# A change to a kernel

A Trainium2 kernel in Tile for eight cores. Each change is traced through the code before it is run; then its result is given, and at the end why.

## The inputs

From the reference program:

~~~python
kernel_name = 'mk_vit_tower_cls_d1_tok_img1024_r4_31c033'
~~~

The reference program's inputs, by name, type and shape, before any split over the cores:

~~~text
x: bfloat16 [64, 3, 96, 96]
cls_tok: bfloat16 [1, 1, 256]
L0_tok_W: bfloat16 [256, 768]
L0_tok_b: bfloat16 [256]
L0_tok_pos_embd: bfloat16 [1, 36, 256]
L0_attn_Wq: bfloat16 [256, 256]
L0_attn_Wk: bfloat16 [256, 256]
L0_attn_Wv: bfloat16 [256, 256]
L0_attn_Wo: bfloat16 [256, 256]
L0_ffn_gate_w: bfloat16 [16, 256]
L0_ffn_gate_bias: bfloat16 [16]
L0_ffn_w1: bfloat16 [16, 128, 256]
L0_ffn_w2: bfloat16 [16, 256, 128]
L0_ffn_w3: bfloat16 [16, 128, 256]
L0_ffn_ws1: bfloat16 [128, 256]
L0_ffn_ws2: bfloat16 [256, 128]
L0_ffn_ws3: bfloat16 [128, 256]
~~~

## The kernel

This version passes the check below.

~~~python
from contextlib import ExitStack
from concourse import bass, mybir
from concourse.replica_groups import get_cc_xor_peer_info
BF = mybir.dt.bfloat16
F32 = mybir.dt.float32
ALU = mybir.AluOpType
ACTF = mybir.ActivationFunctionType
AX = mybir.AxisListType
ET = mybir.EngineType
TILES = [(0, 3), (3, 3), (6, 2)]
ROWS = [(0, 40), (40, 128), (168, 128)]
BIG = 1.0e30
def input_shard_spec():
    e = ("core_a", "core_b", "hbm")
    return {
        "x": (e, None, None, None),
        "L0_ffn_w1": (e, None, None),
        "L0_ffn_w2": (e, None, None),
        "L0_ffn_w3": (e, None, None),
    }
def kernel(tc, ins, outs):
    nc = tc.nc
    ins = {k: v[tuple(slice(None) for _ in v.shape)] for k, v in ins.items()}
    out = outs[0][:, :, :]
    x = ins["x"]
    PE, V, S, G = nc.tensor, nc.vector, nc.scalar, nc.gpsimd
    with ExitStack() as ctx:
        const = ctx.enter_context(tc.tile_pool(name="const", bufs=1))
        work = ctx.enter_context(tc.tile_pool(name="work", bufs=2))
        small = ctx.enter_context(tc.tile_pool(name="small", bufs=6))
        hpool = ctx.enter_context(tc.tile_pool(name="hp", bufs=17))
        dpool = ctx.enter_context(tc.tile_pool(name="dram", bufs=1, space=bass.MemoryType.DRAM))
        psh = ctx.enter_context(tc.psum_pool(name="psh", bufs=1))
        psb = ctx.enter_context(tc.psum_pool(name="psb", bufs=1))
        turns, order = [0], [0, 1, 2, 3, 4]
        def ps(shape, dt=F32, bank=None):
            if bank is None:
                bank = order[turns[0] % 5]
                turns[0] += 1
            return psb.tile(shape, dt, name=f"b{bank}", tag=f"b{bank}")
        def f32(t):
            names = "abcde"[:len(t.shape) - 1]
            return t.rearrange(f"p {' '.join(names)} -> p ({' '.join(names)})").bitcast(F32)
        xs = const.tile([96, 3, 768], BF, name="xs")
        W_sb = const.tile([128, 2, 768], BF, name="W_sb")
        Wt_ = ins["L0_tok_W"].rearrange("(a p) d -> p a d", p=128)
        def load_x(c):
            nc.sync.dma_start(out=xs[:, c, :], in_=x[:, c].rearrange("b (r h) w -> b r (h w)", h=8))
        def load_W(k0, k1):
            nc.sync.dma_start(out=W_sb[:, :, k0 * 128:k1 * 128], in_=Wt_[:, :, k0 * 128:k1 * 128])
        load_x(0)
        load_x(1)
        load_W(0, 2)
        load_x(2)
        load_W(2, 4)
        load_W(4, 6)
        w13 = const.tile([128, 2, 2, 256], BF, name="w13")
        w2n = const.tile([128, 2, 2, 128], BF, name="w2n")
        nc.sync.dma_start(out=w13[:, 0], in_=ins["L0_ffn_w1"].rearrange("e i d -> i e d"))
        nc.sync.dma_start(out=w13[:, 1], in_=ins["L0_ffn_w3"].rearrange("e i d -> i e d"))
        nc.sync.dma_start(out=w2n[:], in_=ins["L0_ffn_w2"].rearrange("e (a p) i -> p e a i", p=128))
        wz = const.tile([128, 256], BF, name="wz")
        V.memset(wz[:], 0.0)
        zt = const.tile([128, 1], F32, name="zt")
        V.memset(zt[:], 0.0)
        posb = const.tile([128, 256], BF, name="posb")
        V.memset(posb[:], 0.0)
        nc.sync.dma_start(out=posb[0:1, :], in_=ins["cls_tok"][0])
        nc.sync.dma_start(out=posb[1:37, :], in_=ins["L0_tok_pos_embd"][0])
        nc.sync.dma_start(out=posb[37:38, :], in_=ins["L0_tok_b"].unsqueeze(0))
        Wq = const.tile([128, 2, 256], BF, name="Wq")
        Wk = const.tile([128, 2, 256], BF, name="Wk")
        Wv = const.tile([128, 2, 256], BF, name="Wv")
        Wo = const.tile([128, 2, 256], BF, name="Wo")
        for t, n in ((Wk, "Wk"), (Wq, "Wq"), (Wv, "Wv"), (Wo, "Wo")):
            nc.sync.dma_start(out=t[:], in_=ins["L0_attn_" + n].rearrange("(a p) d -> p a d", p=128))
        gw = const.tile([16, 256], BF, name="gw")
        nc.sync.dma_start(out=gw[:], in_=ins["L0_ffn_gate_w"])
        gbias = const.tile([128, 16], BF, name="gbias")
        nc.sync.dma_start(out=gbias[:], in_=ins["L0_ffn_gate_bias"].partition_broadcast(128))
        ws13 = const.tile([128, 2, 256], BF, name="ws13")
        ws2 = const.tile([128, 2, 128], BF, name="ws2")
        nc.sync.dma_start(out=ws13[:, 0], in_=ins["L0_ffn_ws1"])
        nc.sync.dma_start(out=ws13[:, 1], in_=ins["L0_ffn_ws3"])
        ident = const.tile([128, 128], BF, name="ident")
        G.memset(f32(ident[:]), 0.0)
        G.affine_select(out=ident[:], in_=ident[:], compare_op=ALU.not_equal, fill=1.0,
                        base=0, pattern=[[-1, 128]], channel_multiplier=1)
        nident = const.tile([128, 128], BF, name="nident")
        G.memset(f32(nident[:]), 0.0)
        G.affine_select(out=nident[:], in_=nident[:], compare_op=ALU.not_equal, fill=-1.0,
                        base=0, pattern=[[-1, 128]], channel_multiplier=1)
        sel_t = const.tile([128, 296], BF, name="sel")
        G.memset(sel_t[:].bitcast(F32), 0.0)
        sel = sel_t[:].rearrange("p (b n) -> p b n", n=37)
        G.affine_select(out=sel, in_=sel, compare_op=ALU.not_equal, fill=1.0,
                        base=-37, pattern=[[0, 8], [0, 37]], channel_multiplier=1)
        G.memset(sel[:, :, 0:1], 0.0)
        for r in (0, 64):
            G.affine_select(out=sel, in_=sel, compare_op=ALU.not_equal, fill=1.0,
                            base=-r, pattern=[[0, 8], [-1, 37]], channel_multiplier=1)
        patchT = const.tile([128, 6, 8, 37], BF, name="patchT")
        G.memset(patchT[:, :, :, 0:1], 0.0)
        mhalf = const.tile([128, 1], F32, name="mhalf")
        G.memset(mhalf[:], -0.5)
        hm = const.tile([128, 8], F32, name="hm")
        G.memset(hm[:], 1.0)
        G.affine_select(out=hm[:], in_=hm[:], compare_op=ALU.is_ge, fill=0.0,
                        base=0, pattern=[[-16, 8]], channel_multiplier=1)
        G.affine_select(out=hm[:], in_=hm[:], compare_op=ALU.is_ge, fill=0.0,
                        base=15, pattern=[[16, 8]], channel_multiplier=-1)
        hm4 = const.tile([128, 4], F32, name="hm4")
        G.tensor_tensor(out=hm4[:], in0=hm[:, 0:4], in1=hm[:, 4:8], op=ALU.add)
        cmask = const.tile([128, 37], BF, name="cmask")
        G.memset(cmask[:], 0.0)
        for r in (0, 64):
            G.affine_select(out=cmask[r:r + 64], in_=cmask[r:r + 64], compare_op=ALU.is_ge, fill=-BIG,
                            base=0, pattern=[[-1, 37]], channel_multiplier=1)
        pexp = []
        for T in range(3):
            t = const.tile([111, 18, 37], BF, name=f"pexp{T}")
            G.memset(t[:, 16:18, :], 0.0)
            pexp.append(t)
        qz = const.tile([128, 2, 8 * 148], BF, name="qz")
        V.memset(qz[:], 0.0)
        ptz = [const.tile([111, 6, 462], BF, name=f"ptz{T}") for T in range(3)]
        for T in range(2):
            S.copy(out=ptz[T][:, :, :350].bitcast(F32), in_=zt[:111].unsqueeze(2).broadcast_to([111, 6, 175]))
        vexp_t = const.tile([111, 8 * 306], BF, name="vexp")
        vexp = vexp_t[:].rearrange("p (b r g d) -> p b r g d", b=8, r=3, g=6)
        vsb = const.tile([128, 3, 3, 6, 17], BF, name="vsb")
        vdram = dpool.tile([296, 3, 6, 17], BF, name="vdram")
        gb05 = const.tile([128, 16], F32, name="gb05")
        comb = const.tile([128, 160], BF, name="comb")
        G.memset(comb[:, 48:160], 0.0)
        yts = const.tile([128, 2, 128], BF, name="yts")
        G.memset(yts[:], 0.0)
        mv2 = const.tile([128, 2, 2], F32, name="mv2")
        rs2 = const.tile([128, 2], F32, name="rs2")
        gs8 = const.tile([128, 3, 8], F32, name="gs8")
        ob = const.tile([128, 3, 256], BF, name="ob")
        oall = const.tile([128, 3, 7, 256], BF, name="oall")
        G.memset(ptz[2][:, :, :240].bitcast(F32), 0.0)
        G.memset(vexp_t[:].bitcast(F32), 0.0)
        G.memset(vsb[:, :, :, 5, 0:16], 0.0)
        G.memset(vsb[:, :, :, :, 16], 1.0)
        G.memset(gs8[:], -BIG)
        def filler(n, rhs, K, bank=None):
            if n:
                fill = ps([128, 256], F32, bank)
                for _ in range(n):
                    PE.matmul(fill[:], lhsT=wz[:K, 0:128], rhs=rhs, start=True, stop=True, skip_group_check=True)
        filler(11, wz[:], 128)
        xsv = xs[:].rearrange("p j (ph wp pw) -> p j wp ph pw", ph=8, wp=6)
        xg = const.tile([96, 3, 6, 8, 16], BF, name="xg")
        for j in range(3):
            V.tensor_copy(out=xg[:, j], in_=xsv[:, j])
        pT4 = patchT[:].rearrange("p (c u) b n -> p c u b n", u=2)
        pTf = patchT[:].rearrange("p k b n -> p k (b n)")
        sel_f = sel_t[:]
        WT = const.tile([128, 6, 2, 128], BF, name="WT")
        WTf = WT[:].rearrange("p k a e -> p k (a e)")
        gT = const.tile([128, 2, 16], BF, name="gT")
        wmine = const.tile([128, 2, 6, 128], BF, name="wmine")
        h_ps, spare = [], []
        with tc.manual_schedule(engines={ET.PE, ET.Activation, ET.DVE}):
            Vc, Sc = V.tensor_copy, S.copy
            def patches(c, *parts):
                n = 6 // len(parts)
                for i, (bank, copy) in enumerate(parts):
                    p = ps([128, n, 8, 6, 2], BF, bank)
                    pf = p[:].rearrange("p w b h u -> p w (b h u)")
                    for w in range(n):
                        PE.transpose(pf[:, w], xg[:, c, i * n + w].rearrange("p a b -> p (a b)"), ident[0:96, 0:96])
                    dst = pT4[:, c, :, :, 1:37].rearrange("p u b (h w) -> p w b h u", w=6)
                    copy(out=dst[:, i * n:(i + 1) * n], in_=p[:])
            def weights(c, bank, copy):
                p = ps([128, 2, 2, 128], BF, bank)
                for k in range(2):
                    for a in range(2):
                        PE.transpose(p[:, k, a, :], W_sb[:, a, (2 * c + k) * 128:(2 * c + k + 1) * 128], ident[:])
                copy(out=WT[:, 2 * c:2 * c + 2], in_=p[:])
            patches(0, (0, Sc))
            filler(1, wz[:], 128, 4)
            patches(1, (1, Sc))
            weights(0, 4, Vc)
            patches(2, (2, Sc), (3, Sc))
            weights(1, 0, Vc)
            weights(2, 1, Vc)
            def own_weights(e, p, lo, hi):
                for k in range(lo, hi):
                    m, a = divmod(k, 2)
                    PE.transpose(p[:, k], w13[:, m, e, a * 128:(a + 1) * 128] if m < 2 else w2n[:, e, a, :], ident[:])
            own0 = ps([128, 6, 128], BF, 4)
            for T in range(3):
                t = psh.tile([128, 512], F32, name=f"h{T}", tag=f"h{T}")
                h_ps.append(t[:, 0:256])
                spare.append(t[:, 256:512])
            def embed(T, lo, hi):
                t0 = ROWS[T][0]
                for k in range(lo, hi):
                    PE.matmul(h_ps[T], lhsT=pTf[:, k, t0:t0 + 128], rhs=WTf[:, k, :], start=(k == 0), stop=False)
                if hi == 6:
                    PE.matmul(h_ps[T], lhsT=sel_f[:, t0:t0 + 128], rhs=posb[:], start=False, stop=True)
            embed(0, 0, 2)
            own_weights(0, own0, 0, 4)
            embed(0, 2, 4)
            embed(1, 0, 2)
            embed(0, 4, 6)
            own_weights(0, own0, 4, 6)
            S.copy(out=wmine[:, 0], in_=own0[:])
            embed(1, 2, 6)
            embed(2, 0, 6)
            p = ps([128, 2, 16], BF, 3)
            for a in range(2):
                PE.transpose(p[:, a], gw[:, a * 128:(a + 1) * 128], ident[:16, :16])
            S.copy(out=gT[:], in_=p[:])
            own1 = ps([128, 6, 128], BF, 2)
            own_weights(1, own1, 0, 6)
            filler(3, WT[:, 0].rearrange("p a e -> p (a e)"), 128)
        walls = [const.tile([128, 8, 768], BF, name=f"wall{e}") for e in range(2)]
        def broadcast(e):
            with tc.collective(replica_groups=[list(range(8))], shared_outs=[walls[e][:]], sems=1) as cc:
                inc = cc.remote_dma_broadcast_einops(walls[e][:], wmine[:, e].rearrange("p s i -> p (s i)"),
                                                     remote_sem=cc.sems[0], repeat="R p f -> S p R f")
                cc.wait_inc(cc.sems[0], inc, acquire=[walls[e][:]])
        broadcast(0)
        xnT = const.tile([128, 2, 296], BF, name="xnT")
        x2T = const.tile([128, 2, 296], BF, name="x2T")
        kT = const.tile([128, 2, 296], BF, name="kT")
        oT = const.tile([128, 2, 296], BF, name="oT")
        kexp = const.tile([128, 2, 4, 296], BF, name="kexp")
        sts, mvs, rss, nbs, xcs, xns = {}, {}, {}, {}, {}, {}
        sps, mxs, qps, os_, rcs, ons = {}, {}, {}, {}, {}, {}
        def span(T):
            b0, ni = TILES[T]
            return b0, ni, ni * 37, b0 * 37
        def rows(T):
            return ROWS[T]
        def stats(T):
            stats_a(T)
            stats_b(T)
        def stats_a(T):
            P = 128
            st = small.tile([128, 6], F32, name="st")
            V.bn_stats(out=st[:P], in_=h_ps[T][:P, :])
            sts[T] = st
        def stats_b(T):
            stats_c(T)
            stats_d(T)
        def stats_c(T):
            P, st = 128, sts[T]
            mv = small.tile([128, 2], F32, name="mv")
            V.bn_aggr(out=mv[:P], in_=st[:P])
            mvs[T] = mv
        def stats_d(T):
            P, mv = 128, mvs[T]
            rs = small.tile([128, 1], F32, name="rs")
            V.tensor_scalar(out=mv[:P, 1:2], in0=mv[:P, 1:2], scalar1=1e-5, scalar2=None, op0=ALU.add)
            G.tensor_tensor(out=rs[:P], in0=mv[:P, 1:2], in1=mhalf[:P], op=ALU.pow)
            rss[T] = rs
        def negmean(T, eng=V):
            P = 128
            nb = small.tile([128, 1], F32, name="nb")
            eng.tensor_scalar(out=nb[:P], in0=mvs[T][:P, 0:1], scalar1=rss[T][:P], scalar2=-1.0, op0=ALU.mult, op1=ALU.mult)
            nbs[T] = nb
        def norm(T, act=False):
            P = 128
            xn = work.tile([128, 256], BF, name="xn", bufs=3)
            if act:
                S.activation(out=xn[:P], in_=h_ps[T][:P, :], func=ACTF.Identity, scale=rss[T][:P], bias=nbs[T][:P])
            else:
                V.tensor_scalar(out=xn[:P], in0=h_ps[T][:P, :], scalar1=mvs[T][:P, 0:1], scalar2=rss[T][:P],
                                op0=ALU.subtract, op1=ALU.mult)
            xns[T] = xn
        def center(T, act=False):
            P = 128
            xc = work.tile([128, 256], F32, name="xc", bufs=2)
            if act:
                nb = small.tile([128, 1], F32, name="nb")
                V.tensor_scalar(out=nb[:P], in0=mvs[T][:P, 0:1], scalar1=-1.0, scalar2=None, op0=ALU.mult)
                S.activation(out=xc[:P], in_=h_ps[T][:P, :], func=ACTF.Identity, bias=nb[:P])
            else:
                V.tensor_scalar(out=xc[:P], in0=h_ps[T][:P, :], scalar1=mvs[T][:P, 0:1], scalar2=None, op0=ALU.subtract)
            xcs[T] = xc
        def unit(T, act=False):
            P = 128
            xn = work.tile([128, 256], BF, name="xn", bufs=3)
            if act:
                S.mul(out=xn[:P], in_=xcs[T][:P], mul=rss[T][:P])
            else:
                V.tensor_scalar(out=xn[:P], in0=xcs[T][:P], scalar1=rss[T][:P], scalar2=None, op0=ALU.mult)
            xns[T] = xn
        def turn(T, dst, copy, bank):
            t0, P = rows(T)
            p = ps([128, 2, 128], BF, bank)
            for a in range(2):
                PE.transpose(p[:, a, :], xns[T][:, a * 128:(a + 1) * 128], ident[:])
            copy(out=dst[:, :, t0:t0 + P], in_=p[:, :, :P])
        VALUES = [(0, 128, 0), (128, 128, 0), (192, 104, 64)]
        def values(i, bank):
            t0, n, lo = VALUES[i]
            p = ps([128, 256], F32, bank)
            for a in range(2):
                PE.matmul(p[:n], lhsT=xnT[:, a, t0:t0 + n], rhs=Wv[:, a, :], start=(a == 0), stop=(a == 1))
            return p
        def values_out(i, p, copy):
            t0, n, lo = VALUES[i]
            copy(out=vsb[lo:n, i, :, 0:5, 0:16], in_=p[lo:n, 0:240].rearrange("p (g r d) -> p r g d", r=3, d=16))
            copy(out=vsb[lo:n, i, 0, 5, 0:16], in_=p[lo:n, 240:256])
            return nc.sync.dma_start(out=vdram[t0 + lo:t0 + n], in_=vsb[lo:n, i])
        def spread_values(lo, hi):
            for r in range(3):
                nc.sync.dma_start(out=vexp[r * 37:(r + 1) * 37, lo:hi, r].rearrange("k b g d -> k b (g d)"),
                                  in_=vdram[lo * 37:hi * 37, r].rearrange("(b k) g d -> k b (g d)", k=37))
        def projection(W, c, bank):
            p = ps([128, 296], F32, bank)
            for a in range(2):
                PE.matmul(p[:], lhsT=W[:, a, c * 128:(c + 1) * 128], rhs=xnT[:, a, :], start=(a == 0), stop=(a == 1))
            return p
        def mask_keys(c, ms):
            for m in ms:
                V.tensor_scalar(out=kexp[:, c, m, :], in0=kT[:, c, :], scalar1=hm4[:, m:m + 1], scalar2=None, op0=ALU.mult)
        def mask_keys_pool(c, m):
            G.tensor_tensor(out=kexp[:, c, m, :], in0=kT[:, c, :], in1=hm4[:, m:m + 1].broadcast_to([128, 296]), op=ALU.mult)
        def spread_queries(c):
            S.mul(out=qz[:, c].rearrange("p (b s) -> p b s", s=148)[:, :, :37],
                  in_=qps[c][:].rearrange("p (b t) -> p b t", t=37), mul=0.25)
        def scores(T, j, bank):
            b0, ni, P, t0 = span(T)
            if bank is None:
                parts = [(c, c + 1, spare[c][:111, 0:148].rearrange("p (c m k) -> p c m k", c=1, k=37)) for c in range(2)]
            else:
                parts = [(0, 2, ps([111, 2, 4, 37], F32, bank)[:])]
            for lo, hi, s in parts:
                PE.matmul(s[:P].rearrange("p c m k -> p (c m k)"), lhsT=sel_t[64 * j:64 * j + 64, t0:t0 + P],
                          rhs=cmask[64 * j:64 * j + 64].unsqueeze(1).broadcast_to([64, 4 * (hi - lo), 37]),
                          start=bank is not None, stop=True, skip_group_check=True)
            sps[T, j] = parts
        def scores_of(T, j, c):
            b0, ni, P, t0 = span(T)
            s = next(s[:P, c - lo] for lo, hi, s in sps[T, j] if lo <= c < hi)
            for i in range(ni):
                b = b0 + i
                PE.matmul(s.rearrange("p m k -> p (m k)"),
                          lhsT=qz[64 * j:64 * j + 64, c, b * 148 - 37 * i:b * 148 - 37 * i + P],
                          rhs=kexp[64 * j:64 * j + 64, c, :, b * 37:(b + 1) * 37],
                          start=False, stop=True, skip_group_check=True)
        def maxima(T, j):
            P = span(T)[2]
            mx = small.tile([111, 8], BF, name="mx")
            for lo, hi, s in sps[T, j]:
                V.tensor_reduce(out=mx[:P, 4 * lo:4 * hi], in_=s[:P].rearrange("p c m k -> p (c m) k"), axis=AX.X, op=ALU.max)
            mxs[T, j] = mx
        def shift(T, j):
            P = span(T)[2]
            for lo, hi, s in sps[T, j]:
                PE.matmul(s[:P].rearrange("p c m k -> p (c m k)"), lhsT=nident[:P, :P],
                          rhs=mxs[T, j][:P, 4 * lo:4 * hi].unsqueeze(2).broadcast_to([P, 4 * (hi - lo), 37]),
                          start=False, stop=True, skip_group_check=True)
        def exps(T, j):
            P = span(T)[2]
            for lo, hi, s in sps[T, j]:
                S.activation(out=pexp[T][:P, 0:16].rearrange("p (c j m) k -> p c j m k", j=2, m=4)[:, lo:hi, j],
                             in_=s[:P], func=ACTF.Exp)
        def probsT(T, *copies):
            P, ni = span(T)[2], span(T)[1]
            pef = pexp[T][:].rearrange("p h k -> p (h k)")
            dst = ptz[T][:, :, :148 * ni].rearrange("p g (i s) -> p g i s", s=148)[:, :, :, :37]
            n = 6 // len(copies)
            for j, (bank, copy) in enumerate(copies):
                pt = ps([111, n, 112], BF, bank)
                for g in range(n):
                    PE.transpose(pt[:, g, :P], pef[:P, (j * n + g) * 111:(j * n + g + 1) * 111], ident[:P, :P])
                copy(out=dst[:, j * n:(j + 1) * n], in_=pt[:, :, 0:P].rearrange("p g (i t) -> p g i t", t=37))
        def attend(T, bank):
            b0, ni, P, t0 = span(T)
            o = ps([128, 18, 17], F32, bank)
            of = o[:].rearrange("p h d -> p (h d)")
            for g in range(6):
                for i in range(ni):
                    PE.matmul(of[:, g * 51:g * 51 + 51], lhsT=ptz[T][:, g, i * 111:i * 111 + 128],
                              rhs=vexp[:, b0 + i, :, g, :],
                              start=(i == 0), stop=(i == ni - 1))
            os_[T] = o
        def recip(T):
            P, o = span(T)[2], os_[T]
            rc = small.tile([111, 16], F32, name="rc")
            V.reciprocal(out=rc[:P], in_=o[:P, 0:16, 16])
            rcs[T] = rc
        def scale(T):
            P, o, rc = span(T)[2], os_[T], rcs[T]
            on = work.tile([111, 16, 16], BF, name="on", bufs=3)
            V.tensor_tensor(out=on[:P], in0=o[:P, 0:16, 0:16], in1=rc[:P].unsqueeze(2).broadcast_to([P, 16, 16]), op=ALU.mult)
            ons[T] = on
        def oturn(T, copy, bank):
            P, t0 = span(T)[2:]
            onf = ons[T][:].rearrange("p h d -> p (h d)")
            p = ps([128, 2, 112], BF, bank)
            for a in range(2):
                PE.transpose(p[:, a, :P], onf[:P, a * 128:(a + 1) * 128], ident[:P, :P])
            copy(out=oT[:, :, t0:t0 + P], in_=p[:, :, :P])
        def project(T):
            t0, P = rows(T)
            for a in range(2):
                PE.matmul(h_ps[T][:P], lhsT=oT[:, a, t0:t0 + P], rhs=Wo[:, a, :], start=False, stop=(a == 1), skip_group_check=True)
        wsT = const.tile([128, 6, 128], BF, name="wsT")
        def shared_weights(bank):
            p = ps([128, 6, 128], BF, bank)
            for s_ in range(6):
                m, a = divmod(s_, 2)
                PE.transpose(p[:, s_], ws13[:, m, a * 128:(a + 1) * 128] if m < 2 else ws2[:, a, :], ident[:])
            return p
        def gate_logits(T):
            t0, P = rows(T)
            for a in range(2):
                PE.matmul(lg[:, T, :], lhsT=x2T[:, a, t0:t0 + 128], rhs=gT[:, a, :], start=(a == 0), stop=(a == 1))
        Vc, Sc = V.tensor_copy, S.copy
        with tc.manual_schedule(engines={ET.PE, ET.Activation, ET.DVE, ET.Pool}):
            stats(0)
            stats(1)
            negmean(0)
            stats(2)
            norm(0, act=True)
            center(2, act=True)
            norm(1)
            turn(0, xnT, Sc, 0)
            G.tensor_scalar(out=gb05[:], in0=gbias[:], scalar1=0.5, scalar2=None, op0=ALU.add)
            S.copy(out=wmine[:, 1, 0:3], in_=own1[:, 0:3])
            filler(2, xns[0][:], 128, 3)
            unit(2)
            turn(1, xnT, Sc, 1)
            t0, P = rows(2)
            for a, bank, copy in ((0, 0, Sc), (1, 3, Vc)):
                p = ps([128, 128], BF, bank)
                PE.transpose(p[:, :P], xns[2][:P, a * 128:(a + 1) * 128], ident[:P, :P])
                copy(out=xnT[:, a, t0:t0 + P], in_=p[:, :P])
            S.copy(out=wmine[:, 1, 3:6], in_=own1[:, 3:6])
            sent = values_out(0, values(0, 4), Vc)
            with tc.issue_after(sent.ins):
                nc.sync.dma_start(out=ws2[:], in_=ins["L0_ffn_ws2"].rearrange("(a p) i -> p a i", p=128))
            kp = [projection(Wk, 0, 3)]
            S.copy(out=kT[:, 0, :], in_=kp[0][:])
            values_out(1, values(1, 1), Sc)
            kp.append(projection(Wk, 1, 0))
            S.copy(out=kT[:, 1, :], in_=kp[1][:])
            mask_keys(0, (0, 1))
            mask_keys_pool(0, 3)
            mask_keys_pool(1, 2)
            values_out(2, values(2, 2), Vc)
            mask_keys(0, (2,))
            qps[0] = projection(Wq, 0, 4)
            spread_queries(0)
            mask_keys(1, (0, 1, 3))
            qps[1] = projection(Wq, 1, 3)
            spread_queries(1)
            spread_values(0, 3)
            spread_values(3, 8)
            scores(0, 0, 1)
            scores(0, 1, 0)
            scores_of(0, 0, 0)
            scores_of(0, 1, 0)
            scores(1, 0, 4)
            scores(1, 1, 2)
            scores(2, 0, 3)
            scores(2, 1, None)
            scores_of(0, 0, 1)
            maxima(0, 0)
            scores_of(0, 1, 1)
            maxima(0, 1)
            for j in range(2):
                scores_of(1, j, 0)
                scores_of(1, j, 1)
                maxima(1, j)
            for j in range(2):
                scores_of(2, j, 0)
                scores_of(2, j, 1)
                maxima(2, j)
            for j in range(2):
                shift(0, j)
                exps(0, j)
            gate0 = small.tile([111, 1], BF, name="gate0")
            G.tensor_copy(out=gate0[:74], in_=mxs[2, 1][:74, 0:1])
            broadcast(1)
            for j in range(2):
                shift(1, j)
                exps(1, j)
            probsT(0, (1, Vc))
            for j in range(2):
                shift(2, j)
                exps(2, j)
            probsT(1, (4, Vc))
            attend(0, 0)
            recip(0)
            probsT(2, (3, Sc), (1, Vc))
            attend(1, 2)
            scale(0)
            recip(1)
            attend(2, 4)
            oturn(0, Sc, 1)
            scale(1)
            recip(2)
            scale(2)
            oturn(1, Sc, 3)
            project(0)
            oturn(2, Sc, 0)
            tl = const.tile([1, 1], F32, name="tl")
            S.activation(out=tl[:], in_=pexp[2][0:1, 15, 0:1], func=ACTF.Silu)
            stats_a(0)
            stats_c(0)
            project(1)
            stats_a(1)
            stats_d(0)
            project(2)
            stats_a(2)
            for T in (1, 2):
                V.bn_aggr(out=mv2[:, T - 1], in_=sts[T][:])
                mvs[T], rss[T] = mv2[:, T - 1], rs2[:, T - 1:T]
            V.tensor_scalar(out=mv2[:, :, 1], in0=mv2[:, :, 1], scalar1=1e-5, scalar2=None, op0=ALU.add)
            G.tensor_tensor(out=rs2[:], in0=mv2[:, :, 1], in1=mhalf[:].broadcast_to([128, 2]), op=ALU.pow)
            center(1, act=True)
            center(2)
            norm(0)
            p = shared_weights(4)
            lg = ps([128, 3, 16], F32, 0)
            unit(2, act=True)
            unit(1)
            late = ons[2][:].rearrange("p h d -> p (h d)")[:74]
            filler(11, late, 74, 1)
            turn(0, x2T, Sc, 2)
            turn(1, x2T, Sc, 3)
            turn(2, x2T, Vc, 1)
            filler(2, late, 74, 2)
            gate_logits(0)
            gate_logits(1)
            gate_logits(2)
            V.tensor_copy(out=wsT[:, 0:3], in_=p[:, 0:3])
            V.tensor_copy(out=wsT[:, 3:6], in_=p[:, 3:6])
            N = 128
            th = const.tile([128, 3, 16], F32, name="th")
            S.activation(out=th[:N], in_=lg[:N], func=ACTF.Tanh, scale=0.5)
            sb = const.tile([128, 3, 4, 4], F32, name="sb")
            sbf = sb[:].rearrange("p t g e -> p t (g e)")
            V.scalar_tensor_tensor(out=sbf[:N], in0=th[:N], scalar=0.5, in1=gb05[:N].unsqueeze(1).broadcast_to([N, 3, 16]),
                                   op0=ALU.mult, op1=ALU.add)
            V.tensor_reduce(out=gs8[:N, :, 0:4], in_=sb[:N], axis=AX.X, op=ALU.max)
            m8 = const.tile([128, 3, 8], F32, name="m8")
            for T in range(3):
                V.max(out=m8[:N, T, :], in_=gs8[:N, T, :])
            V.memset(m8[:N, :, 2:8], -2 * BIG)
            gr = const.tile([128, 3, 8], F32, name="gr")
            for T in range(3):
                V.match_replace(out=gr[:N, T, :], in_to_replace=m8[:N, T, :], in_values=gs8[:N, T, :], imm_value=2 * BIG)
            pen = const.tile([128, 3, 4], F32, name="pen")
            V.tensor_scalar(out=pen[:N], in0=gr[:N, :, 0:4], scalar1=BIG, scalar2=-BIG, op0=ALU.is_lt, op1=ALU.mult)
            sm2 = const.tile([128, 3, 16], F32, name="sm2")
            V.tensor_tensor(out=sm2[:N].rearrange("p t (g e) -> p t g e", g=4), in0=sb[:N],
                            in1=pen[:N].unsqueeze(3).broadcast_to([N, 3, 4, 4]), op=ALU.add)
            n8 = const.tile([128, 3, 8], F32, name="n8")
            rep = const.tile([128, 3, 16], F32, name="rep")
            for T in range(3):
                V.max(out=n8[:N, T, :], in_=sm2[:N, T, :])
            V.memset(n8[:N, :, 4:8], -2 * BIG)
            for T in range(3):
                V.match_replace(out=rep[:N, T, :], in_to_replace=n8[:N, T, :], in_values=sm2[:N, T, :], imm_value=2 * BIG)
            sc = const.tile([128, 3, 16], F32, name="sc")
            sc_ins = G.tensor_scalar(out=sc[:N], in0=th[:N], scalar1=0.5, scalar2=0.5, op0=ALU.mult, op1=ALU.add)
            V.scalar_tensor_tensor(out=comb[:, 0:48].rearrange("p (t e) -> p t e", e=16), in0=rep[:N], scalar=BIG, in1=sc[:N], op0=ALU.is_gt, op1=ALU.mult)
            cT = const.tile([16, 296], BF, name="cT")
            cdram = dpool.tile([16, 296], BF, name="cdram")
            cball = const.tile([128, 16, 296], BF, name="cball")
            def spread_comb():
                p = ps([128, 296], BF)
                for T, (t0, P) in enumerate(ROWS):
                    PE.transpose(p[:, t0:t0 + 128], comb[:, T * 16:T * 16 + 128], ident[:])
                V.tensor_copy(out=cT[:], in_=p[:16])
                nc.sync.dma_start(out=cdram[:], in_=cT[:])
                pairs = cdram[:].rearrange("(r e) t -> e r t", e=2)
                for k in range(4):
                    nc.sync.dma_start(out=cball[:, k * 4:(k + 1) * 4, :],
                                      in_=pairs[k // 2, k % 2 * 4:k % 2 * 4 + 4].partition_broadcast(128))
            wsrc = [walls[e // 8][:, e % 8, :] for e in range(16)]
            wsrc.append(wsT[:].rearrange("p s i -> p (s i)"))
            us, sls, hts = [], [], []
            turns[0], order[:] = 0, (2, 3, 1, 4, 0)
            def expert(e):
                w = wsrc[e]
                p1, p3 = ps([128, 296]), ps([128, 296])
                for p, o in ((p1, 0), (p3, 256)):
                    for a in range(2):
                        PE.matmul(p[:], lhsT=w[:, o + a * 128:o + (a + 1) * 128], rhs=x2T[:, a, :],
                                  start=(a == 0), stop=(a == 1))
                sl = hpool.tile([128, 296], BF, name="sl")
                S.activation(out=sl[:], in_=p1[:], func=ACTF.Silu)
                u = hpool.tile([128, 296], BF, name="u")
                S.copy(out=u[:], in_=p3[:])
                sls.append(sl)
                us.append(u)
            def hidden(*experts):
                for e in experts:
                    ht = hpool.tile([128, 296], BF, name="ht")
                    V.tensor_tensor(out=ht[:], in0=us[e][:], in1=sls[e][:], op=ALU.mult)
                    hts.append(ht)
            def weigh(*experts):
                for e in experts:
                    hc = hpool.tile([128, 296], BF, name="hc")
                    (G if e % 4 == 3 else V).tensor_tensor(out=hc[:], in0=cball[:, e], in1=hts[e][:], op=ALU.mult)
                    hts[e] = hc
            def y_matmul(T, e):
                t0 = rows(T)[0]
                PE.matmul(h_ps[T][:], lhsT=hts[e][:, t0:t0 + 128], rhs=wsrc[e][:, 512:768],
                          start=False, stop=(e == 15), skip_group_check=True)
            with tc.issue_after(sc_ins.ins):
                G.memset(f32(oall[:]), 0.0)
            for e in range(4):
                expert(e)
            hidden(0, 1)
            for e in range(4, 14):
                expert(e)
                if e == 5:
                    spread_comb()
                if e > 4:
                    hidden(e - 3)
            weigh(0, 1, 2, 3)
            expert(14)
            hidden(11, 12)
            weigh(4, 5, 6, 7)
            expert(15)
            hidden(13, 14)
            weigh(8, 9, 10, 11)
            expert(16)
            hidden(15, 16)
            weigh(12, 13, 14, 15)
            yt = ps([128, 2, 40])
            early, late = range(8), (16, *range(8, 16))
            def yt_matmul(e):
                for a in range(2):
                    PE.matmul(yt[:, a, :], lhsT=wsrc[e][:, 512 + a * 128:512 + (a + 1) * 128], rhs=hts[e][:, 0:40],
                              start=(e + a == 0), stop=(e == 15), skip_group_check=True)
            for e in early:
                y_matmul(1, e)
            for e in early:
                y_matmul(2, e)
            for e in early:
                yt_matmul(e)
            for e in late:
                y_matmul(1, e)
            for e in late:
                yt_matmul(e)
            S.copy(out=yts[:, :, 0:40], in_=yt[:])
            for e in late[:4]:
                y_matmul(2, e)
            for a in range(2):
                PE.matmul(h_ps[0][:, a * 128:(a + 1) * 128], lhsT=yts[:, a, :], rhs=ident[:], start=False, stop=True,
                          skip_group_check=True)
            for e in late[4:]:
                y_matmul(2, e)
        ov = out.rearrange("(r b) n d -> r (b n) d", r=8)
        with tc.collective(replica_groups=[list(range(8))], shared_outs=[oall[:]], sems=5) as cc:
            done = {}
            for T, copy in ((1, V.tensor_copy), (0, V.tensor_copy), (2, S.copy)):
                t0, P = ROWS[T]
                copy(out=ob[:P, T, :], in_=h_ps[T][:P, :])
                (S if T == 2 else nc.sync).dma_start(out=ov[0, t0:t0 + P, :], in_=ob[:P, T, :])
            for arm in tc.SwitchCoreId([ET.Pool, ET.SP], n=256):
                rank = arm.logical % 8
                peers = [get_cc_xor_peer_info(arm.logical - rank + r, r, node_id_4=arm.node_id_4) for r in range(8)]
                for T in (1, 0, 2):
                    t0, P = ROWS[T]
                    if rank == 0:
                        if T == 1:
                            cc.wait_entry_barrier(synchronizes=[oall[:]])
                        cc.wait_inc(cc.sems[T], sum(bin(p.peer_dma_mask).count("1") for p in peers[1:]),
                                    acquire=[oall[:, T]])
                        nc.sync.dma_start(out=ov[1:8, t0:t0 + P, :].rearrange("r p d -> p r d"), in_=oall[:P, T])
                    else:
                        p = peers[rank]
                        n = bin(p.peer_dma_mask).count("1")
                        sent = done.setdefault(n, (*cc.sems, None)[3 + len(done)])
                        cc.remote_dma(oall[:P, T, rank - 1, :], ob[:P, T, :], remote_sem=cc.sems[T], pid=p.peer_pid,
                                      routing_id=p.peer_routing_id, dma_engine_mask=p.peer_dma_mask, local_sem=sent)
                        cc.wait_inc(sent, n, acquire_for_writing=[ob[:P, T, :]], block_collective=T == 2)
~~~

## The check

Each version is built for the chip and then run in the instruction-level simulator with its race detector on. The run must end, and the outputs must be finite and agree with the reference within bounds. A version can fail by a data race, a semaphore race, a deadlock, NaN or inf, wrong values, a read of memory that it has not written, or a refusal by the build. The simulator fills memory that was never written with NaN and refuses most reads of bytes that still belong to an earlier tile. Tile gives a tile its slot at its first write; tiles of one tag take their slots in the order in which the code first writes them, while other ready work may be reordered; a deadlock over slots is found when the kernel is built. The race detector takes semaphore waits and drains, with what follows from them, as order. Queue order serves between TensorE's matmuls and transposes, except in the row-tile case below; on another engine it does not order a compute instruction's write after an earlier compute instruction's read, whatever the distance. It also counts as data races, when nothing orders them, two engines on one PSUM bank and 32-partition quadrant, reads included; two matmuls from different row tiles of one tiling mode into one bank and quadrant; and two Pool instructions in which different Q7 cores both read or both write the same 16 partitions, the cores being counted from each operand's start partition. A wait on an engine's compute instruction covers its earlier compute instructions. Most reads of SBUF or PSUM bytes last written under another tensor's name are refused, padding included.

## Change 1, to the kernel above

~~~diff
--- before.py
+++ after.py
@@ -54,11 +54,6 @@
         load_x(2)
         load_W(2, 4)
         load_W(4, 6)
-        w13 = const.tile([128, 2, 2, 256], BF, name="w13")
-        w2n = const.tile([128, 2, 2, 128], BF, name="w2n")
-        nc.sync.dma_start(out=w13[:, 0], in_=ins["L0_ffn_w1"].rearrange("e i d -> i e d"))
-        nc.sync.dma_start(out=w13[:, 1], in_=ins["L0_ffn_w3"].rearrange("e i d -> i e d"))
-        nc.sync.dma_start(out=w2n[:], in_=ins["L0_ffn_w2"].rearrange("e (a p) i -> p e a i", p=128))
         wz = const.tile([128, 256], BF, name="wz")
         V.memset(wz[:], 0.0)
         zt = const.tile([128, 1], F32, name="zt")
@@ -68,6 +63,11 @@
         nc.sync.dma_start(out=posb[0:1, :], in_=ins["cls_tok"][0])
         nc.sync.dma_start(out=posb[1:37, :], in_=ins["L0_tok_pos_embd"][0])
         nc.sync.dma_start(out=posb[37:38, :], in_=ins["L0_tok_b"].unsqueeze(0))
+        w13 = const.tile([128, 2, 2, 256], BF, name="w13")
+        w2n = const.tile([128, 2, 2, 128], BF, name="w2n")
+        nc.sync.dma_start(out=w13[:, 0], in_=ins["L0_ffn_w1"].rearrange("e i d -> i e d"))
+        nc.sync.dma_start(out=w13[:, 1], in_=ins["L0_ffn_w3"].rearrange("e i d -> i e d"))
+        nc.sync.dma_start(out=w2n[:], in_=ins["L0_ffn_w2"].rearrange("e (a p) i -> p e a i", p=128))
         Wq = const.tile([128, 2, 256], BF, name="Wq")
         Wk = const.tile([128, 2, 256], BF, name="Wk")
         Wv = const.tile([128, 2, 256], BF, name="Wv")
@@ -202,19 +202,14 @@
                     PE.matmul(h_ps[T], lhsT=pTf[:, k, t0:t0 + 128], rhs=WTf[:, k, :], start=(k == 0), stop=False)
                 if hi == 6:
                     PE.matmul(h_ps[T], lhsT=sel_f[:, t0:t0 + 128], rhs=posb[:], start=False, stop=True)
-            embed(0, 0, 2)
+            for T in range(3):
+                embed(T, 0, 2)
+            embed(0, 2, 6)
+            embed(1, 2, 6)
             own_weights(0, own0, 0, 4)
-            embed(0, 2, 4)
-            embed(1, 0, 2)
-            embed(0, 4, 6)
+            S.copy(out=wmine[:, 0, 0:4], in_=own0[:, 0:4])
+            embed(2, 2, 6)
             own_weights(0, own0, 4, 6)
-            S.copy(out=wmine[:, 0], in_=own0[:])
-            embed(1, 2, 6)
-            embed(2, 0, 6)
-            p = ps([128, 2, 16], BF, 3)
-            for a in range(2):
-                PE.transpose(p[:, a], gw[:, a * 128:(a + 1) * 128], ident[:16, :16])
-            S.copy(out=gT[:], in_=p[:])
             own1 = ps([128, 6, 128], BF, 2)
             own_weights(1, own1, 0, 6)
             filler(3, WT[:, 0].rearrange("p a e -> p (a e)"), 128)
@@ -419,6 +414,7 @@
         with tc.manual_schedule(engines={ET.PE, ET.Activation, ET.DVE, ET.Pool}):
             stats(0)
             stats(1)
+            V.tensor_copy(out=wmine[:, 0, 4:6], in_=own0[:, 4:6])
             negmean(0)
             stats(2)
             norm(0, act=True)
@@ -426,6 +422,10 @@
             norm(1)
             turn(0, xnT, Sc, 0)
             G.tensor_scalar(out=gb05[:], in0=gbias[:], scalar1=0.5, scalar2=None, op0=ALU.add)
+            p = ps([128, 2, 16], BF, 4)
+            for a in range(2):
+                PE.transpose(p[:, a], gw[:, a * 128:(a + 1) * 128], ident[:16, :16])
+            S.copy(out=gT[:], in_=p[:])
             S.copy(out=wmine[:, 1, 0:3], in_=own1[:, 0:3])
             filler(2, xns[0][:], 128, 3)
             unit(2)
~~~

### Trace

1. The diff, hunk by hunk.
- Hunks 1 and 2: `w13`, `w2n` and their three loads move behind the `posb` loads. Same tiles and shapes, all in pool `const`.
- Hunk 3: PE order changes. `embed(T, 0, 2)` runs for all T first. `S.copy(out=wmine[:, 0], ...)` becomes `S.copy(out=wmine[:, 0, 0:4], in_=own0[:, 0:4])`. The gate transposes (bank 3) leave this block.
- Hunk 4: `V.tensor_copy(out=wmine[:, 0, 4:6], in_=own0[:, 4:6])` is added after `stats(1)` in the second manual block (DVE, bank b4).
- Hunk 5: the gate transposes and `S.copy(out=gT[:], ...)` arrive after the `gb05` line, now in bank 4.

2. Moved loads. Are `w13` and `w2n` still written before a reader? The only readers are `own_weights(e, p, lo, hi)` calls, inside the first manual block and far below the moved loads. The DMAs write all of `w13[:, 0]`, `w13[:, 1]` and `w2n[:]`. Tile puts the semaphore between each load and its transposes. The `posb` loads come after `V.memset(posb[:], 0.0)` as before. The order costs time only.

3. The embed order. `embed(0,0,2)`, `embed(1,0,2)` and `embed(2,0,2)` have k=0 with start=True in banks h0, h1 and h2. Then `embed(0,2,6)` runs k=2..5 and the `posb` matmul, and so do T=1 and T=2.
 Can one start clear another group's bits? The Trainium skill's PSUM page says a first matmul clears the whole 2 KiB bank on the quadrants it writes, and only that bank. The three groups sit in three tags `h0`, `h1`, `h2`, each 512 fp32, a full bank. Nothing has yet been written to `spare`. Each group gets k=0..5 and the closing matmul once. The sums are the same.

4. `own0` in bank 4. The shape [128, 6, 128] bf16 is 1536 bytes, one bank. PE writes k=0..3, ScalarE reads 0:4 into `wmine[:, 0, 0:4]`, PE writes k=4,5, and DVE later reads 4:6.
 Does PE collide with the ScalarE read in the bank? Tile serialises a same-bank pair of two engines within one tensor, so the k=4 transpose waits for the copy. `embed(2, 2, 6)` lies between on PE and needs nothing from that copy. The copy waits for k=3 only. There is no cycle. These bf16 transposes overwrite and never accumulate, so the bits do not matter, and k=4,5 do not touch columns 0:4.

5. Who writes `wmine[:, 0, 4:6]`, and who reads it? The writers of `wmine[:, 0]` are now:
- `S.copy(out=wmine[:, 0, 0:4], in_=own0[:, 0:4])`, in the first manual block;
- `V.tensor_copy(out=wmine[:, 0, 4:6], in_=own0[:, 4:6])`, in the second, after `stats(1)`.
 The reader is `cc.remote_dma_broadcast_einops(walls[e][:], wmine[:, e].rearrange("p s i -> p (s i)"), ...)` with e=0, called by `broadcast(0)`. That call stands directly after `walls = [...]`, between the two manual blocks. So the program order is: write slots 0..3, read slots 0..5, write slots 4..5.
 Per partition the source is 6*128 = 768 bf16, or 1536 bytes. Bytes 0..1023 are written, and bytes 1024..1535 are not at the point where the read is recorded.

6. Could the late DVE write still be taken as the producer? Tile's dependencies come from the access history at each instruction. When the broadcast is traced, the history of `wmine[:, 0]` holds only the ScalarE copy of 0:4. The broadcast can wait for that and nothing else. The DVE copy, traced later, sees an earlier reader of its bytes, so the edge it can get is a write after a read, which would hold the DVE copy behind the broadcast. No line makes the broadcast wait for the DVE copy.
 Is there an earlier fill of `wmine`? It is declared by `wmine = const.tile([128, 2, 6, 128], BF, name="wmine")`. No memset of it is printed, and its other writes are to `wmine[:, 1, ...]`. Pool `const` has bufs=1 and its own tag per name, so no earlier value of slots 4..5 exists. The broadcast therefore reads 512 bytes per partition that were never written.

7. What do these bytes feed? Slots 4..5 are the w2 transposes; `wsrc[e][:, 512:768]` is the rhs of `y_matmul` and the lhsT of `yt_matmul` for e 0..7. The NaN fill would thus land in `walls[0][:, :, 512:768]` on every core and then in `h_ps`, `ob` and the output. Even if the read itself were let through, finite results would not follow.

8. Does the late write add a race? `broadcast(0)` waits only on `cc.sems[0]` with `acquire=[walls[e][:]]`, and names no local semaphore for its source. The last collective does, by `acquire_for_writing=[ob[:P, T, :]]`. Whether the builder orders the DVE write behind the outgoing reads is not printed. If it does not, the two accesses to `wmine[:, 0, 4:6]` are also unordered. That is a second, possible fault. The missing writer before the read is plain from the program order.

9. The gate transposes in bank 4. The previous b4 tile is `own0`, whose last reader is the new DVE copy. The next b4 tile after the gate's is in `values(0, 4)`.
 Is there a slot cycle? PE reaches the gate transposes after `turn(0)`, whose input needs `norm(0)` on ScalarE, fed by `negmean(0)` on DVE. The new copy stands before `negmean(0)` on DVE and needs only the k=5 transpose, and possibly the end of the broadcast's read. None of these waits for the gate. `values_out(0, values(0, 4), Vc)` comes after `S.copy(out=gT[:], ...)` in code order, so the slot frees. `gT` is first read in `gate_logits`, much later. Bank 3 no longer holds the gate tile, and `filler(2, xns[0][:], 128, 3)` follows the `patches(2, ...)` tile there. This place closes.

10. Weighing. The DMA, embed and gate moves hold. The split of the `wmine[:, 0]` copy leaves slots 4..5 written only after the broadcast that sends them. The read of never-written bytes is met first, at the broadcast. A race with the late write, or NaN downstream, comes second. The forecast is a failure by a read of unwritten memory.

Verdict before the run: it reads memory that it has not written, or goes out of bounds (chance of passing: 3 in 100).

### Result

The version read memory that it had not written, or went out of bounds.

~~~text
concourse.bass_interp.WorkerFailure: Worker process crashed during simulation: 1 (exit code 1), 2 (exit code 1), 3 (exit code 1), 4 (exit code 1), 5 (exit code 1)
Worker 1 raised RuntimeError: Attempt to read data for sbuf tensor wmine_241 (id: 49) accessed memory that's partially uninitialized
(The other workers' errors are in this exception's `raised`, and on stderr.)
~~~

## Trying a fix

Steps 5 and 6 found this: the partly uninitialized `wmine_241` is `wmine`, read by `broadcast(0)` before the DVE copy writes slots 4 and 5. That copy must come ahead of the broadcast in program order, directly behind its transposes, which keeps the split copy.

~~~diff
--- before.py
+++ after.py
@@ -211,4 +211,5 @@
             embed(2, 2, 6)
             own_weights(0, own0, 4, 6)
+            V.tensor_copy(out=wmine[:, 0, 4:6], in_=own0[:, 4:6])
             own1 = ps([128, 6, 128], BF, 2)
             own_weights(1, own1, 0, 6)
@@ -415,5 +416,4 @@
             stats(0)
             stats(1)
-            V.tensor_copy(out=wmine[:, 0, 4:6], in_=own0[:, 4:6])
             negmean(0)
             stats(2)
~~~

Both writers of `wmine[:, 0]` now precede `broadcast(0)`, which can wait for ScalarE and DVE, so all 768 elements are written. On bank b4 the DVE read follows the k=5 transpose, itself behind the ScalarE read. DVE needs nothing later, so no cycle arises, and the gate tile still follows the last reader of `own0`. `wmine[:, 1]` is full before `broadcast(1)`. A hidden fault in the moved gate transposes is the remaining risk, and it looks small. Chance of passing: 90 in 100.

The patched version passed the check.

The pass confirms that with the DVE copy ahead of `broadcast(0)` the send finds all six slots written; it also clears the embed order and the bank 4 gate transposes, though only together, and the patched version was not run on a chip. The patch cures the fault. It keeps the split copy, but gives up the change's place for the DVE half behind `stats(0)` and `stats(1)`. Calling `broadcast(0)` later, behind that copy, is another place to mend.

## Why change 1 failed

A dependency is taken from the accesses traced before an instruction, as the trace's step 6 says of Tile, so outside loops, and with no wait or dependency added by hand, a reader can wait only for writers that stand ahead of it in the program. Before the change, `S.copy(out=wmine[:, 0], in_=own0[:])` filled all six slots ahead of the call. A chip would be harmed too: by the code, nothing holds the send for the DVE copy, so whatever lies in slots 4 and 5 would reach every core as w2 (not run).

The trace in hindsight. The forecast was right. Step 5 decided it, by listing the two writers around the reader; step 6 closed the escape that the later write might count as producer. Their numbers recount. Step 8 left a possible second fault open, the late DVE write against the outgoing reads: the early read stopped the run first, so this result does not settle it. The patched version lacks it, since there the DVE copy precedes the send and no later write to `wmine[:, 0]` is printed. Step 7's NaN path was not run.

To carry over. When a copy that fills a send buffer is split and one part moves later, check that every part still stands, in program order, before the broadcast that reads the whole buffer.
